# A change to a kernel

A Trainium2 kernel in Tile. Each change is traced through the code before it is run; then its result is given, and at the end why.

## The inputs

From the reference program:

~~~python
kernel_name = 'mk_gnn_preln_d1_gnn_r8_da88e5'
~~~

The reference program's inputs, by name, type and shape:

~~~text
x: float32 [12500, 128]
src: int32 [412500]
dst: int32 [412500]
edge_attr_64: float32 [412500, 64]
L0_gnn_Wn: float32 [128, 128]
L0_gnn_bn: float32 [128]
L0_gnn_Wq: float32 [128, 128]
L0_gnn_bq: float32 [128]
L0_gnn_Wk: float32 [128, 128]
L0_gnn_bk: float32 [128]
L0_gnn_Wv: float32 [128, 128]
L0_gnn_bv: float32 [128]
L0_gnn_We: float32 [64, 128]
L0_gnn_be: float32 [128]
L0_gnn_A1: float32 [384, 128]
L0_gnn_b1: float32 [128]
L0_gnn_A2: float32 [128, 8]
L0_gnn_b2: float32 [8]
L0_gnn_gamma: float32 [128]
L0_gnn_beta: float32 [128]
~~~

## The kernel

This version passes the check below. Parts that the changes do not touch are left out, as marked.

~~~python
from contextlib import ExitStack
from itertools import chain
import concourse.bass as bass
import concourse.tile as tile
from concourse import mybir
from concourse.bass import ds, ts
from concourse.masks import make_identity
from concourse._compat import with_exitstack
FP = mybir.dt.float32
BF = mybir.dt.bfloat16
F16 = mybir.dt.float16
I32 = mybir.dt.int32
U8 = mybir.dt.uint8
F8 = mybir.dt.float8e4
AF = mybir.ActivationFunctionType
ALU = mybir.AluOpType
AX = mybir.AxisListType
ET = mybir.EngineType
PSUM = bass.MemoryType.PSUM
DRAM = bass.MemoryType.DRAM
P = 128
D = 128
DE = 64
H = 8
EPS = 1e-5
SLOPE = 0.2
SUPER = 8
WIN = 42
QUAD = 4
UNIT = (2, 3, 4)
RING = 72
RROWS = 20
UNIT_TILES = 12
LANES = 8
QBLOCKS = 12
TABS = 3
OUT = 128
STR = 5
DIG = 10
PIECE = 100
ROW = 2 * D + 1
MARK = 2048.0
MAGIC = float(3 << 22)
NGRP = 4
AHEAD_GRP = 6
NB = 4
FIRST = 1
BEHIND = 3
AHEAD = 140
LEAD = 4
SURE = 3.75
CHUNKS = ((57, 4), (46, 4), (46, 4), (45, 4), (45, 4), (45, 4), (45, 4), (33, 3), (24, 2), (17, 2))
BECAUSE = "worked out within these bounds on the chip"
def _ceil(a, b):
    return -(-a // b)
def mixed(*jobs):
    jobs = [[g, max(n, 1), 0] for g, n in jobs]
    while jobs:
        job = min(jobs, key=lambda j: (j[2] + 0.5) / j[1])
        try:
            next(job[0])
            job[2] += 1
        except StopIteration:
            jobs.remove(job)
            continue
        yield
def interleave(*jobs):
    for _ in mixed(*jobs):
        pass
def some_steps(job, n):
    for _ in range(n):
        next(job, None)
        yield
class Later:
    def __init__(self):
        self.now = 0
        self.todo = {}
    def after(self, steps, job):
        self.todo.setdefault(self.now + steps, []).append(job)
    def step(self):
        self.now += 1
        for job in self.todo.pop(self.now, []):
            job()
    def rest(self):
        while self.todo:
            self.step()
            yield
@with_exitstack
def kernel_body(ctx: ExitStack, tc: tile.TileContext, n_edges, x, src, dst, ea, w_nv, w_qt, w_kt,
                    w_et, a1, a2, rows, cols, b2, out):
    nc = tc.nc
    NP = x.shape[0]
    NTN = NP // P
    NT = src.shape[1]
    NG = NT // SUPER
    NBIN = DIG * DIG
# ... lines 97 to 100 left out
    for i, (n, _) in enumerate(CHUNKS):
# ... lines 102 to 104 left out
    NC = len(chunks)
# ... lines 106 to 129 left out
    NU = max(units_in)
    def quads_of(ct, nb):
        apart = [(s * ct + a, s * ct + min(a + QUAD, ct)) for s in range(nb) for a in range(0, ct, QUAD)]
        whole = [(a, min(a + QUAD, nb * ct)) for a in range(0, nb * ct, QUAD)]
        return apart if len(apart) == len(whole) else whole
    units = []
    start = 0
    for c, (_, _, ct, _) in enumerate(chunks):
# ... lines 138 to 149 left out
    const = ctx.enter_context(tc.tile_pool(name="const", bufs=1))
    keep = ctx.enter_context(tc.tile_pool(name="keep", bufs=1))
    dram = ctx.enter_context(tc.tile_pool(name="dram", bufs=1, space=DRAM))
    hn_tab = dram.tile([NP, D], FP, name="hn_tab")
    q_tab = dram.tile([NP, 3 * D], BF, name="q_tab")
    kv_tab = dram.tile([NP, 6 * D], BF, name="kv_tab")
    off_d = dram.tile([NT, P], U8, name="off_d")
    pl_d = dram.tile([4 * most_tiles, P], U8, name="pl_d")
    qrow_d = dram.tile([P, NT], I32, name="qrow_d")
    flag_d = dram.tile([P, NT], FP, name="flag_d")
    tab = dram.tile([spare + 8 * STR * P, ROW], FP, name="tab")
    late = ctx.enter_context(tc.tile_pool(name="late", bufs=1))
# ... lines 162 to 165 left out
    def wait_for(ins, other, reason):
        tc.add_manual_dep(ins, other.name, mybir.DependencyInfo(mybir.DependencyClass.Sync, mybir.DependencyReason.DATA),
                          reason=reason)
    def clear_ends(c):
        size = chunks[c][2] * P
        k = size - from_slot[c]
        for b in range(NTN if k > 0 else 0):
            at = base_of[c] + (b + 1) * size
            i = nc.sync.dma_start(out=tab[at - k:at, :].rearrange("(p j) r -> p (j r)", j=2), in_=blank[0:k // 2, :])
            for other in chain(*sent[:c]):
                tc.declare_no_dep(i.ins, other, reason="edges of the chunks before take no slot that is zeroed")
            ends_of[c].append(i.ins)
            yield
    ident = const.tile([P, P], FP, name="ident")
    make_identity(nc, ident)
    ident_b = const.tile([P, P], BF, name="ident_b")
    nc.vector.tensor_copy(ident_b, ident)
    ones = const.tile([P, P], FP, name="ones")
    nc.vector.memset(ones, 1.0)
    scratch = ExitStack()
    once = scratch.enter_context(tc.tile_pool(name="once", bufs=1))
    first = once.tile([P, P], FP, name="first")
# ... lines 188 to 190 left out
    nc.vector.scalar_tensor_tensor(first, ident, MARK, first, op0=ALU.mult, op1=ALU.add)
    first_b = const.tile([P, P], F16, name="first_b")
    nc.vector.tensor_copy(first_b, first)
    rest_b = const.tile([P, P], F16, name="rest_b")
    nc.vector.tensor_sub(rest_b, ones, first)
    def iota(name, n, base, step, mult, kind=FP, p=P, pattern=None):
        i = once.tile([p, n], I32, name=name + "_i")
        nc.gpsimd.iota(i, pattern=pattern or [[step, n]], base=base, channel_multiplier=mult)
        f = const.tile([p, n], kind, name=name)
        nc.vector.tensor_copy(f, i)
        return f
    slot_of = [iota(f"slot_of{c}", ct, 0, 1, ct) for c, (_, _, ct, _) in enumerate(chunks)]
    filled = [late.tile([P, NTN], FP, name=f"filled{c}") for c in range(4)]
    carry = [late.tile([P, NTN], FP, name=f"carry{c}") for c in range(2)]
    hole = late.tile([P, 8], FP, name="hole")
    hole_i = late.tile([P, 8], I32, name="hole_i")
    zeros = late.tile([P, ROW], FP, name="zeros")
    nc.vector.memset(zeros, 0.0)
    shift_of = [late.tile([P, 1], FP, name=f"shift_of{c}") for c in range(2)]
    iota_f = iota("iota_f", P, 1, 1, 0)
    bins_f = iota("bins_f", NBIN, 0, 1, 0)
    bins_b = const.tile([P, NBIN, STR], BF, name="bins_b")
# ... lines 213 to 217 left out
    rows_in = const.tile([STR * DIG, DIG], FP, name="rows_in")
# ... lines 219 to 221 left out
    same = const.tile([STR * DIG, STR], FP, name="same")
    first_row = once.tile([STR * DIG, 1], FP, name="first_row")
# ... lines 224 to 226 left out
    third = const.tile([P, 1], FP, name="third")
# ... lines 228 to 232 left out
    a2_sb = const.tile([P, 32], FP, name="a2_sb")
    nc.vector.memset(a2_sb, 0.0)
    nc.scalar.dma_start(out=a2_sb[:, :H], in_=a2)
    b2_all = const.tile([P, H + 1], FP, name="b2_all")
# ... lines 237 to 240 left out
    w_ea = const.tile([P, 2, D], FP, name="w_ea")
    pools = [ctx.enter_context(tc.tile_pool(name="count", bufs=2)), ctx.enter_context(tc.tile_pool(name="plan", bufs=1)),
             ctx.enter_context(tc.tile_pool(name="ps_c", bufs=1, space=PSUM))]
    beside = []
    def pools_of(c):
        return beside if c == 1 else pools
    ps_t = ctx.enter_context(tc.tile_pool(name="ps_t", bufs=1, space=PSUM))
    t_bank = ps_t.tile([P, 512], FP, name="t_bank")
    with tc.tile_pool(name="bias_row", bufs=1) as bp:
        b2_row = bp.tile([1, 32], FP, name="b2_row")
# ... lines 251 to 257 left out
    beta3 = const.tile([3, D], BF, name="beta3")
# ... lines 259 to 261 left out
    place1 = keep.tile([P, NT], U8, name="place1")
    block = keep.tile([P, NT], U8, name="block")
    base_i = keep.tile([1, NG], I32, name="base_i")
    trips = keep.tile([1, NC + 1], I32, name="trips")
    left = keep.tile([P, 1], FP, name="left")
    nc.vector.memset(left, 0.0)
    t_end = n_edges // P
    live = keep.tile([P, NT - t_end + 1], FP, name="live")
    slots = {}
    bounds = {}
    def index(c):
        g0, n, _, _ = chunks[c]
        t0, m = g0 * SUPER, n * SUPER
        raw_src, raw_dst = (xp.tile([P, most_cols], I32, name=name)[:, :m] for name in ("raw_src", "raw_dst"))
# ... lines 276 to 278 left out
        whole, f, offset = (xp.tile([P, most_cols + STR], FP, name=name)[:, :m] for name in ("whole", "f", "offset"))
# ... lines 280 to 287 left out
        head = xp.tile([1, NG], FP, name="head")
# ... lines 289 to 296 left out
        nc.vector.scalar_tensor_tensor(raw_src, f, float(P), whole, op0=ALU.mult, op1=ALU.add)
        inside = xp.tile([P, most_cols + STR], FP, name="whole")[:, :m]
# ... lines 299 to 312 left out
        for k, at in enumerate(range(0, m, QUAD * P)):
# ... lines 314 to 318 left out
            off_t = xp.tile([P, QUAD, P], U8, name=f"off_t{k % 2}")
# ... lines 320 to 328 left out
    def index_steps(c):
        return 12 + 2 * _ceil(chunks[c][1] * SUPER, QUAD * P)
    def whole_run():
        if t_end < NT:
            e_i = xp.tile([P, NT - t_end], I32, name="e_i")
            nc.gpsimd.iota(e_i, pattern=[[P, NT - t_end]], base=t_end * P, channel_multiplier=1)
            nc.vector.tensor_scalar(live[:, :NT - t_end], e_i, float(n_edges), None, op0=ALU.is_lt)
        bound_i = xp.tile([1, NG], I32, name="bound_i")
        nc.gpsimd.iota(bound_i, pattern=[[AHEAD, NG]], base=FIRST * NB * P - BEHIND * AHEAD - WIN, channel_multiplier=0)
        bounds["all"] = xp.tile([1, NG], FP, name="bound")
        nc.vector.tensor_scalar(bounds["all"], bound_i, float(NP - WIN), None, op0=ALU.min)
# ... lines 340 to 342 left out
    def count(c):
        g0, n, _, _ = chunks[c]
        cp, ip, ps_c = pools_of(c)
        hist = ps_c.tile([P, 512], FP, name="run")
# ... lines 347 to 351 left out
        for p0 in range(first_tile, last_tile, piece):
            w = min(piece, last_tile - p0)
            deep = ip.tile([P, piece if c == 0 else NBIN * STR // 2], FP, name="f" if c == 0 else "deep")
# ... lines 355 to 357 left out
            hi = cp.tile([P, piece], BF, name="hi")
# ... lines 359 to 361 left out
            lo = ip.tile([P, piece], BF, name="lo")
# ... lines 363 to 366 left out
            for t0 in range(0, w, wide):
                groups = _ceil(min(wide, w - t0), STR)
                if c == 0:
                    both = [xp.tile([P, wide * DIG], F16, name=f"one{i}_{t0 // wide % 2}") for i in range(2)]
                else:
                    one = cp.tile([P, NBIN, STR], F16, name="one").rearrange("p a b -> p (a b)")
# ... lines 373 to 387 left out
        below[c] = so = pools_of(c)[1].tile([STR * DIG, STR + 1, DIG], FP, name="below")
# ... lines 389 to 394 left out
    def plan(c):
        ct = chunks[c][2]
        _, ip, ps_c = pools_of(c)
        bank = ps_c.tile([P, 512], FP, name="run")
        tens = ip.tile([P, NBIN * STR // 2], FP, name="deep")[:STR * DIG, 0:NBIN]
# ... lines 400 to 404 left out
        least = ip.tile([P, 2], FP, name="least")
# ... lines 406 to 437 left out
    def values(row, engine, high):
        return nc.values_load_multi_w_load_instructions(
            row, engines=[engine], min_val=0, max_val=high, skip_runtime_bounds_check_because=BECAUSE)[1]
    def place_slots(c):
        g0, n, ct, tiles = chunks[c]
# ... lines 443 to 445 left out
        slots[c] = [late.tile([P, batch], I32, name=f"slots{c % 2}_{k}") for k in range(_ceil(nt, batch))]
        flags = {}
        first_none = max(0, t_end - g0 * SUPER)
        run = ps_c.tile([P, 512], FP, name="run")
        strips = run[:, :STR * NBIN].rearrange("p (b s) -> p b s", s=STR)
        half = DIG // 2
        for a in range(0, DIG, half):
            tens = ip.tile([P, NBIN * STR // 2], FP, name="deep")[:STR * DIG, :]
# ... lines 454 to 465 left out
        def select(t0):
            m = min(STR, nt - t0)
            if t0 % batch == 0:
                w = min(batch, nt - t0)
                near[:] = [cp.tile([P, batch], BF, name="near")]
                nc.vector.tensor_copy(near[0][:, :w], block[:, g0 * SUPER + t0:g0 * SUPER + t0 + w])
            one = cp.tile([P, NBIN, STR], F16, name="one")
            nc.vector.tensor_tensor(
                one[:, :, :m], bins_b[:, :, :m],
                near[0][:, t0 % batch:t0 % batch + m].unsqueeze(1).to_broadcast([P, NBIN, m]), op=ALU.is_equal)
            ones_of[t0] = one[:, :, :m]
        def add(t0, matrix):
            o = ones_of[t0]
            nc.tensor.matmul(strips[:, :, :o.shape[2]], lhsT=matrix, rhs=o, start=False, stop=False, skip_group_check=True)
        to_put = []
        def put_flags():
            for t0, t1, rank in to_put:
                nc.sync.dma_start(out=flag_d[:, g0 * SUPER + t0:g0 * SUPER + t1], in_=rank[:, :t1 - t0])
            to_put.clear()
        def settle(t0, t1):
# ... lines 486 to 490 left out
            rank = cp.tile([P, 8 * STR], FP, name="rank")
# ... lines 492 to 494 left out
            to = cp.tile([P, 8 * STR], FP, name="to")
            if c < NC - 1:
                nxt = chunks[c + 1][2] * P
                far = cp.tile([P, 8 * STR], FP, name="far")
# ... lines 499 to 511 left out
            some = cp.tile([P, 1], FP, name="some")
# ... lines 513 to 516 left out
        for t0 in range(0, nt, STR):
# ... lines 518 to 523 left out
            if t0 == done:
                flags[t0] = cp.tile([P, batch], FP, name="num")
# ... lines 526 to 533 left out
    def ready(c):
        yield from count(c)
        yield from plan(c)
        yield from place_slots(c)
    def ready_steps(c):
        nt = chunks[c][1] * SUPER
        return _ceil(nt, (8 if c == 0 else 5) * STR) + 4 + 2 * _ceil(nt, STR)
    def ready_planned():
        return _ceil(chunks[0][1] * SUPER, 8 * STR) + 3
    def ready_enough():
        return ready_steps(0) - 2 * _ceil(chunks[0][1] * SUPER, STR) + 2 * 8 + 1
    def nodes():
        xts, hns, partss, rests, tpos, hTs, means, sqs, rs, mp = {}, {}, {}, {}, {}, {}, {}, {}, {}, {}
        size = {b: min(NB, NTN - b * NB) for b in range(_ceil(NTN, NB))}
        def load(b):
            n = size[b]
            xts[b] = np_.tile([P, NB, D], FP, name="xt")
            nc.sync.dma_start(out=xts[b][:, :n, :], in_=x_c[:, b * NB:b * NB + n, :])
        def centre(b):
            n, y = size[b], xts[b][:, :size[b], :]
            mean = np_.tile([P, NB], FP, name="mean_n")
            nc.vector.tensor_reduce(mean[:, :n], y, AX.X, ALU.add)
            nc.vector.tensor_scalar(mean[:, :n], mean[:, :n], 1.0 / D, None, op0=ALU.mult)
            nc.vector.tensor_sub(y, y, mean[:, :n].unsqueeze(2).to_broadcast([P, n, D]))
        def square(b):
            n = size[b]
            sqs[b] = np_.tile([P, NB, D], FP, name="sq_n")
            nc.scalar.activation(sqs[b][:, :n, :], xts[b][:, :n, :], AF.Square)
        def spread(b):
            n = size[b]
            var = np_.tile([P, NB], FP, name="var_n")
            nc.vector.tensor_reduce(var[:, :n], sqs.pop(b)[:, :n, :], AX.X, ALU.add)
            rs[b] = np_.tile([P, NB], FP, name="rstd_n")
            nc.vector.tensor_scalar(rs[b][:, :n], var[:, :n], 1.0 / D, EPS, op0=ALU.mult, op1=ALU.add)
        def root(b):
            nc.scalar.activation(rs[b][:, :size[b]], rs[b][:, :size[b]], AF.Sqrt)
        def scale(b):
            n, y = size[b], xts[b][:, :size[b], :]
            r = rs.pop(b)
            nc.vector.reciprocal(r[:, :n], r[:, :n])
            nc.vector.tensor_mul(y, y, r[:, :n].unsqueeze(2).to_broadcast([P, n, D]))
        def turn(b):
            tpos[b] = tps.tile([P, NB, P], FP, name="tp")
            xt = xts.pop(b)
            for j in range(size[b]):
                nc.tensor.transpose(tpos[b][:, j, :], xt[:, j, :], ident)
        def relu(b):
            n = size[b]
            hTs[b] = np_.tile([P, NB, P], FP, name="hT")
            nc.scalar.activation(hTs[b][:, :n, :], tpos.pop(b)[:, :n, :], AF.Relu)
            hns[b] = np_.tile([P, NB, D], FP, name="hn")
            partss[b] = np_.tile([P, NB, 3, 3 * D], BF, name="parts")
        def project(b, j):
            mp[b, j] = mps.tile([P, 4, D], FP, name="mp")
            flat = mp[b, j].rearrange("p a d -> p (a d)")
            nc.tensor.matmul(flat, lhsT=hTs[b][:, j, :], rhs=w_all.rearrange("p a d -> p (a d)"), start=True, stop=False,
                             skip_group_check=True)
            nc.tensor.matmul(flat, lhsT=once3, rhs=bias3, start=False, stop=True, skip_group_check=True)
        def keep_h(b, j):
            nc.scalar.activation(hns[b][:, j, :], mp[b, j][:, 0, :], AF.Copy)
        def upper(b, j):
            nc.scalar.activation(partss[b][:, j, 0, :], mp[b, j][:, 1:4, :].rearrange("p a d -> p (a d)"), AF.Copy)
        def lower(b, j):
            rests[b, j] = rest = np_.tile([P, 3 * D], FP, name="rest")
            nc.vector.tensor_sub(rest, mp.pop((b, j))[:, 1:4, :].rearrange("p a d -> p (a d)"), partss[b][:, j, 0, :])
        def middle(b, j):
            nc.scalar.activation(partss[b][:, j, 1, :], rests[b, j], AF.Copy)
        def lowest(b, j):
            nc.vector.tensor_sub(partss[b][:, j, 2, :], rests.pop((b, j)), partss[b][:, j, 1, :])
        def store(b):
            t0, n = b * NB, size[b]
            parts = partss.pop(b)[:, :n]
            for s in range(3):
                i = nc.sync.dma_start(out=kv_c[:, t0:t0 + n, ts(s, 2 * D)], in_=parts[:, :, s, D:])
                for other in win_loads:
                    tc.declare_no_dep(i.ins, other, reason="windows before lie in nodes that were done by then")
            nc.scalar.dma_start(out=hn_c[:, t0:t0 + n, :], in_=hns.pop(b)[:, :n, :])
            for s in range(3):
                nc.scalar.dma_start(out=q_c[:, t0:t0 + n, ts(s, D)], in_=parts[:, :, s, 0:D])
            stored[0] += n
        when = {}
        def at(t, order, job, *args):
            when.setdefault(t, []).append((order, len(when.get(t, ())), job, args))
# ... lines 617 to 638 left out
    acc = ctx.enter_context(tc.tile_pool(name="acc", bufs=1)).tile([P, NTN, D], FP, name="acc")
    most = late.tile([P, 1], FP, name="most")
    sums = late.tile([P, 1], FP, name="sums")
    less_of = [late.tile([P, NU], FP, name=f"less_of{c}") for c in range(2)]
    nothing = late.tile([P, 1], FP, name="nothing")
    nc.vector.memset(nothing, 1e30)
    sums_of = [late.tile([P, NU], FP, name=f"sums_of{c}") for c in range(2)]
    def sum_chunk(c, most_in):
# ... lines 647 to 650 left out
        if c > 0:
            fade = late.tile([P, 1], FP, name="fade_sums")
# ... lines 653 to 656 left out
        part = late.tile([P, 1], FP, name="part_sums")
# ... lines 658 to 660 left out
    def newest(top_of, old, new, pool):
        top = pool.tile([P, 1], FP, name="top")
        nc.vector.tensor_reduce(top, top_of, AX.X, ALU.max)
        nc.tensor.transpose(t_bank[0:1, 0:P], top, ident)
        top1 = pool.tile([1, 1], FP, name="top1")
        nc.vector.tensor_reduce(top1, t_bank[0:1, 0:P], AX.X, ALU.max)
        nc.tensor.matmul(t_bank[:, 0:1], lhsT=ones[0:1, :], rhs=top1, start=True, stop=True)
        shift = pool.tile([P, 2], FP, name="shift")
# ... lines 669 to 671 left out
        fade = pool.tile([P, 1], FP, name="fade")
        nc.scalar.activation(fade, shift[:, 1:2], AF.Exp, bias=shift[:, 0:1], scale=1.0)
        return fade, shift[:, 0:1]
    rring = ctx.enter_context(tc.tile_pool(name="pr", bufs=1)).tile([P, RROWS, ROW], FP, name="row")
    main = ctx.enter_context(ExitStack())
    p2 = main.enter_context(tc.tile_pool(name="p2", bufs=3))
    p1 = main.enter_context(tc.tile_pool(name="p1", bufs=2))
    ps_row = main.enter_context(tc.tile_pool(name="ps_row", bufs=2, space=PSUM))
    xp = setup.enter_context(tc.tile_pool(name="index", bufs=1))
# ... lines 681 to 683 left out
    np_ = setup.enter_context(tc.tile_pool(name="nodes", bufs=2))
    node_steps = nodes()
    for _ in range(15):
        next(node_steps)
    weights = setup.enter_context(tc.tile_pool(name="weights", bufs=1))
    blank = weights.tile([P, 2 * ROW], FP, name="blank")
    nc.vector.memset(blank, 0.0)
    w_all = weights.tile([P, 4, D], FP, name="w_all")
    bias_all = weights.tile([P, 4, D], FP, name="bias_all")
    bias3 = weights.tile([3, 4 * D], BF, name="bias3")
    once3 = weights.tile([3, P], BF, name="once3")
    nc.vector.memset(once3, 1.0)
    with tc.tile_pool(name="prep", bufs=1) as prep, tc.tile_pool(name="prep_ps", bufs=1, space=PSUM) as pps:
        row_bc = prep.tile([P, 3, D], FP, name="row_bc")
# ... lines 698 to 701 left out
        a1_sb = prep.tile([P, 3, D], FP, name="a1_sb")
        nc.sync.dma_start(out=a1_sb, in_=a1.rearrange("(s p) d -> p s d", p=P))
        wt = prep.tile([P, 3, D], FP, name="wt")
        for i, w in enumerate((w_qt, w_kt, w_et)):
            nc.sync.dma_start(out=wt[:, i, :], in_=w)
        col = prep.tile([P, 3], FP, name="col")
        nc.sync.dma_start(out=col, in_=cols)
        fold = pps.tile([P, 4, D], FP, name="fold")
# ... lines 710 to 714 left out
        colb = prep.tile([P, 3, P], FP, name="colb")
        for i in range(3):
            nc.vector.tensor_copy(colb[:, i, :], col[:, i:i + 1].to_broadcast([P, P]))
        bias_ps = pps.tile([P, D], FP, name="bias_ps")
# ... lines 719 to 724 left out
        mean = prep.tile([P, 4], FP, name="mean_w")
# ... lines 726 to 730 left out
        beta = prep.tile([1, D], FP, name="beta")
        beta_parts = prep.tile([1, 3, D], BF, name="beta_parts")
        nc.scalar.dma_start(out=beta, in_=rows[4:5, :])
        bias_parts = prep.tile([1, 3, 4 * D], BF, name="bias_parts")
# ... lines 735 to 745 left out
    tps = setup.enter_context(tc.tile_pool(name="t_ps", bufs=1, space=PSUM))
    mps = setup.enter_context(tc.tile_pool(name="m_ps", bufs=2, space=PSUM))
    beside += [setup.enter_context(tc.tile_pool(name="count1", bufs=2)), setup.enter_context(tc.tile_pool(name="plan1", bufs=1)),
               setup.enter_context(tc.tile_pool(name="ps_c1", bufs=1, space=PSUM))]
    def nodes_for(g):
        while stored[0] * P < min(NP, FIRST * NB * P + AHEAD * (g - BEHIND)):
            next(node_steps)
    def first_nodes():
        while stored[0] < FIRST * NB and next(node_steps, 0) is None:
            yield
    first_ready = ready(0)
    for _ in indexing:
# ... lines 758 to 761 left out
    interleave((some_steps(first_ready, rest), rest), (first_nodes_done, 24))
    def scatter(c, g, k, row):
        g0 = chunks[c][0]
        m = min(P, n_edges - (g * SUPER + k) * P)
        if m > 0:
            t = (g - g0) * SUPER + k
            assert c < 2 or loaded[0] >= first_unit[c - 1] - 1
            i = nc.gpsimd.indirect_dma_start(
                out=tab[:, :], out_offset=bass.IndirectOffsetOnAxis(ap=slots[c][t // (8 * STR)][:m, t % (8 * STR):t % (8 * STR) + 1], axis=0),
                in_=row[:m, :], in_offset=None)
            for other in [*(sent[c - 1] if c else ()), *sent[c]][1 - LANES:]:
                tc.declare_no_dep(i.ins, other, reason="every edge has a slot of its own")
            for other in loads_of[c - 1] if c else ():
                tc.declare_no_dep(i.ins, other, reason="the edges of a chunk go to its own part of the table and the next")
            for other in chain(*ends_of[c + 1:]):
                tc.declare_no_dep(i.ins, other, reason="edges of the chunks before take no slot that is zeroed")
            if t == 0:
                for other in loads_of[c - 2] if c > 1 else ():
                    wait_for(i.ins, other, "the next part of the table has been read")
                assert c == 0 or c >= TABS or from_slot[c] == chunks[c][2] * P or len(ends_of[c]) == NTN
                for other in ends_of[c] if c < TABS else ():
                    wait_for(i.ins, other, "zeros are written before edges")
            sent[c].append(i.ins)
    halves = SUPER // 2
    loaded = [-1]
    taken = [0]
    def next_bank(c):
        taken[0] += 1
        if c > 0 and taken[0] % 3 == 0:
            return t_bank
        return ps_row.tile([P, 512], FP, name="row_ps")
    def first_stage():
        chunk_of = [c for c, (_, n, _, _) in enumerate(chunks) for _ in range(n)]
        win_v = kv_tab.rearrange("n (s d) -> (n s) d", s=3)
        later = Later()
        got = {}
        state = {}
        def load(g):
            c = chunk_of[g]
            g0, n, _, _ = chunks[c]
            i = g - g0
            ea_g = p2.tile([P, halves * P], FP, name="ea_t")
            nc.sync.dma_start(out=ea_g, in_=ea[g])
            if i % 8 == 0:
                state["bases"] = values(base_i[0:1, g:g + min(8, g0 + n - g)], ET.SP, NP - WIN)
            kv = p2.tile([3 * WIN, 2 * D], BF, name="kv")
            nodes_for(g if c == 0 else NG)
            i = nc.sync.dma_start(out=kv, in_=win_v[ds(state["bases"][i % 8] * 3, 3 * WIN), :])
            win_loads.append(i.ins)
            offs = p2.tile([3 * WIN, SUPER * P], U8, name="offs")
            nc.sync.dma_start(out=offs, in_=off_d[g * SUPER:(g + 1) * SUPER, :].rearrange("t e -> (t e)").unsqueeze(0)
                              .to_broadcast([3 * WIN, SUPER * P]))
            got[g] = ea_g, kv, offs
        def select(g):
            ea_g, kv, offs = got[g]
            sel = p1.tile([3 * WIN, SUPER * P], F8, name="sel")
            for k in range(2):
                part = ts(k, halves * P)
                nc.vector.tensor_scalar(sel[:, part], offs[:, part], third[:3 * WIN, :], None, op0=ALU.is_equal, saturate=False)
            got[g] = ea_g, kv, sel
        def evict(g, k, bank):
            at = (g * halves + k) * 2 % RROWS
            row = rring[:, at:at + 2, :]
            if k % 2 == 0:
                nc.scalar.activation(rring[:, at:at + 4, 0:1].rearrange("p (k b) r -> p k (b r)", b=2),
                                     place1[:, g * SUPER:(g + 1) * SUPER].rearrange("p (b k) -> p k b", b=2)[:, k:k + 2, :],
                                     AF.Copy)
            nc.scalar.activation(row[:, :, 1:ROW], bank, AF.Copy)
            for b in range(2):
                scatter(chunk_of[g], g, b * halves + k, row[:, b, :])
        load(0)
        load(1)
        select(0)
        for g in range(NG):
            for k in range(halves):
                later.step()
                ea_g, kv, sel = got[g]
                bank = next_bank(chunk_of[g]).rearrange("p (b d) -> p b d", b=2)
                nc.tensor.matmul(bank[:, :, 0:D], lhsT=ea_g[:, ts(k, P)], rhs=w_ea, start=True, stop=False,
                                 skip_group_check=True)
                for b in range(2):
                    nc.tensor.matmul(bank[:, b, :], lhsT=sel[:, ts(b * halves + k, P)], rhs=kv, start=False, stop=True,
                                     skip_group_check=True)
                later.after(1, lambda g=g, k=k, bank=bank: evict(g, k, bank))
                if k == 0 and g + 2 < NG:
                    load(g + 2)
                if k == 1 and g + 1 < NG:
                    select(g + 1)
                while chunk_of[g] == 0 and node_at[0] * chunks[0][1] * halves < node_at[1] * (g * halves + k + 1):
                    next(node_steps, None)
                    node_at[0] += 1
                yield
        yield from later.rest()
    def second_stage():
        rows_of, qws, plss, state = {}, {}, {}, {}
        held = pb.tile([P, RING, ROW], FP, name="rows_of")
        held_q = pb.tile([P, QBLOCKS, 3 * D], BF, name="qw")
        state["s_ps"] = ps_s.tile([P, 512], FP, name="s_ps")
        nc.vector.memset(state["s_ps"], 0.0)
        def load(i):
            w = units[i]
            c, b, nb, ct, n = w["c"], w["b"], w["nb"], w["ct"], w["n"]
            assert len(sent[c]) == min((chunks[c][0] + chunks[c][1]) * SUPER, _ceil(n_edges, P)) - chunks[c][0] * SUPER
            loaded[0] = i
            rows_of[i] = held[:, place_of[i]:place_of[i] + n, :]
            at = base_of[c] + b * ct * P
            got = nc.sync.dma_start(out=rows_of[i].rearrange("p (u j) r -> p u j r", u=nb),
                                    in_=tab[at:at + nb * ct * P, :].rearrange("(u p j) r -> p u j r", p=P, u=nb))
            for other in sent[c + 1] if c + 1 < NC else ():
                tc.declare_no_dep(got.ins, other, reason="the edges of a chunk go to its own part of the table and the next")
            for other in chain(sent[c][-2 * LANES:], holes_of[c][-2 * LANES:]):
                wait_for(got.ins, other, "a block's edges are in the table before it is read")
            loads_of[c].append(got.ins)
        def load_q(i):
            b, nb = units[i]["b"], units[i]["nb"]
            qws[i] = held_q[:, q_place[i]:q_place[i] + nb, :]
            nc.sync.dma_start(out=qws[i], in_=q_tab.rearrange("(p t) d -> p t d", p=P)[:, b:b + nb, :])
        def places(i):
            n = units[i]["n"]
            state["turned", i] = bank = next_bank(units[i]["c"] + 1)
            nc.tensor.transpose(bank[:n, 0:P], rows_of[i][:, 0:n, 0:1].rearrange("p j r -> p (j r)"), ident)
        def put_places(i):
            n = units[i]["n"]
            plT = p3.tile([most_tiles, P], U8, name=f"plT{i % 2}")
            nc.scalar.activation(plT[:n, :], state.pop(("turned", i))[:n, 0:P], AF.Copy)
            at = i % 4 * most_tiles
            queue = nc.sync if units[i]["c"] == NC - 1 else nc.scalar
            queue.dma_start(out=pl_d[at:at + n, :], in_=plT[:n, :])
        def spread_places(i):
            n = units[i]["n"]
            plss[i] = p1.tile([P, most_tiles * P], U8, name="pls")
            at = i % 4 * most_tiles
            nc.sync.dma_start(out=plss[i][:, 0:n * P], in_=pl_d[at:at + n, :].rearrange("t e -> (t e)").unsqueeze(0)
                              .to_broadcast([P, n * P]))
        def select(i):
            n = units[i]["n"] * P
            size = QUAD * P if units[i]["c"] < NC - 1 else n
            sel = p1.tile([P, most_tiles * P], F8, name="sel_q")
            for a in range(0, n, size):
                b = min(a + size, n)
                nc.vector.tensor_scalar(sel[:, a:b], plss[i][:, a:b], part1, None, op0=ALU.is_equal, saturate=False)
            plss[i] = sel
        def turn(i, q):
            a, b = units[i]["quads"][q]
            ct = units[i]["ct"]
            h_ps = ps_h.tile([P, QUAD * P], FP, name="h_ps")
# ... lines 908 to 916 left out
        def steep(i, q):
            a, b = units[i]["quads"][q]
            m = b - a
            h_ps = state.pop((i, q))[:, 0:m * P]
            low = p3.tile([P, QUAD * P], FP, name="low")[:, 0:m * P]
            nc.scalar.activation(low, h_ps, AF.Copy, scale=SLOPE)
            nc.vector.tensor_max(rows_of[i][:, a:b, 1:D + 1],
                                 h_ps.rearrange("p (j e) -> p j e", j=m), low.rearrange("p (j e) -> p j e", j=m))
        def heads_of(i):
            n = units[i]["n"]
            for r in range(4):
                nc.tensor.matmul(state["s_ps"][32 * r:32 * (r + 1), 0:n * 32].rearrange("p (t e) -> p t e", t=n), lhsT=a2_sb,
                                 rhs=rows_of[i][:, 0:n, 1 + 32 * r:1 + 32 * (r + 1)], start=True, stop=True,
                                 skip_group_check=True)
        def by_slot(i):
            n = 32 * units[i]["n"]
            state["zt"] = p3.tile([P, most_tiles * 32], FP, name="zt")
            nc.vector.transpose(state["zt"][:, 0:n], state["s_ps"][:, 0:n])
        def scores(i):
            w = units[i]
            c, b, nb, ct, n = w["c"], w["b"], w["nb"], w["ct"], w["n"]
            none = ps.tile([P, most_tiles], FP, name="none")[:, 0:n]
            nc.vector.tensor_tensor(none.rearrange("p (u j) -> p u j", u=nb), slot_of[c].unsqueeze(1).to_broadcast([P, nb, ct]),
                                    filled[c % 4][:, b:b + nb].unsqueeze(2).to_broadcast([P, nb, ct]), op=ALU.is_ge)
            summed = ps.tile([P, most_tiles], FP, name="summed")[:, 0:n]
# ... lines 942 to 945 left out
            state["score", i] = score = ps.tile([P, most_tiles], FP, name="score")
            state["top"] = ps.tile([P, 1], FP, name="top_of")
            nc.vector.tensor_tensor_reduce(score[:, 0:n], summed, none, 1.0, -3e38, op0=ALU.add, op1=ALU.max,
                                           accum_out=state["top"])
        def spread_top(i):
            nc.tensor.matmul(state["s_ps"][:, 0:P], lhsT=state["top"].to_broadcast([P, P]), rhs=ident, is_transpose=True,
                             start=True, stop=True, skip_group_check=True)
        def before(i):
            return less_of[units[i - 1]["c"] % 2][:, units[i - 1]["u"]:units[i - 1]["u"] + 1] if i > 0 else nothing
        def greatest(i):
            c, u = units[i]["c"], units[i]["u"]
            nc.vector.tensor_scalar(state["s_ps"][:, 0:P], state["s_ps"][:, 0:P], -1.0, before(i), op0=ALU.mult, op1=ALU.min,
                                    accum_out=less_of[c % 2][:, u:u + 1])
        def pieces(i):
            w = units[i]
            old = unit_of[w["c"] - 1]
            return w["b"] // old, (w["b"] + w["nb"] - 1) // old - w["b"] // old + 1
        def exponentials(i):
            c, u, n = units[i]["c"], units[i]["u"], units[i]["n"]
            score = state["score", i][:, 0:n]
            less = less_of[c % 2][:, u:u + 1]
            nc.scalar.activation(score, score, AF.Exp, bias=less, accum_out=sums_of[c % 2][:, u:u + 1])
            if c > 0:
                u0, k = pieces(i)
                state["fade", i] = ps.tile([P, UNIT[-1]], FP, name="fade_of")
                nc.scalar.activation(state["fade", i][:, 0:k], less_of[1 - c % 2][:, u0:u0 + k], AF.Exp, bias=less, scale=-1.0)
        def add_weights(c):
            sum_chunk(c, p3.tile([P, NU], FP, name="most_in"))
        def weights(i, q):
            state["w", i, q] = ws = []
            a, b = units[i]["quads"][q]
            for t in range(a, b):
                w = pw.tile([P, P], FP, name="w")
                ws.append(w)
                if units[i]["c"] == NC - 1 and t == b - 1:
                    state["peak", i, q] = w, t
                    continue
                nc.vector.tensor_scalar(w, iota_f, rows_of[i][:, t, 0:1], state["score", i][:, t:t + 1],
                                        op0=ALU.is_equal, op1=ALU.mult)
        def peaks(i, q):
            w, t = state.pop(("peak", i, q))
            nc.scalar.activation(w, iota_f, AF.Abs, bias=rows_of[i][:, t, 0:1], scale=-1.0)
            nc.scalar.activation(w, w, AF.Relu, bias=state["score", i][:, t:t + 1], scale=-4.0)
        def products(i, q):
            ct = units[i]["ct"]
            if q == 0:
                state["o_ps"] = ps_o.tile([P, 512], FP, name="o_ps")
            for t, w in enumerate(state.pop(("w", i, q)), units[i]["quads"][q][0]):
                nc.tensor.matmul(state["o_ps"][:, ts(t // ct, D)], lhsT=w, rhs=rows_of[i][:, t, D + 1:ROW], start=t == 0,
                                 stop=t % ct == ct - 1, skip_group_check=True)
        def add_sums(i):
            w = units[i]
            c, b, nb = w["c"], w["b"], w["nb"]
            state.pop(("score", i))
            if c == 0:
                nc.vector.tensor_copy(acc[:, b:b + nb, :].rearrange("p a d -> p (a d)"), state["o_ps"][:, 0:nb * D])
                return
            fade = state.pop(("fade", i))
            u0, n = pieces(i)
            for k in range(n):
# ... lines 1006 to 1011 left out
        def at(when, turn_, job, *args):
            plan_of.setdefault(when, []).append((turn_, len(plan_of[when]) if when in plan_of else 0, job, args))
        for i, w in enumerate(units):
            c, nq = w["c"], w["nq"]
            qs = range(len(w["quads"]))
            t = 2 * w["start"]
            at(load_at(i), 2, load, i)
            at(max(load_at(i), q_free[i]), 2, load_q, i)
            first = t - 11
            at(first, 3, places, i)
            at(first + 1, 0, put_places, i)
            at(first + (5 if nq > 2 else 4), 0, spread_places, i)
            at(t - 1, 3, select, i)
            for q in qs:
# ... lines 1026 to 1033 left out
            at(t + 3, 2, exponentials, i)
            if w["u"] == units_in[c] - 1 and c < NC - 1:
                at(t + 4, 4, add_weights, c)
            t = 2 * w["start"] + w["lag"]
# ... lines 1038 to 1043 left out
        for when in range(min(plan_of), max(plan_of) + 1):
            for _, _, job, args in sorted(plan_of.get(when, []), key=lambda j: j[:2]):
                job(*args)
            yield
    def ring(size, length, done):
        place, owner, free = [], [None] * size, []
        for i, w in enumerate(units):
            at = place[-1] + length(units[i - 1]) if i else 0
            if at + length(w) > size:
                at = 0
            place.append(at)
            free.append(max((done(units[j]) for j in owner[at:at + length(w)] if j is not None), default=None))
            owner[at:at + length(w)] = [i] * length(w)
        return place, free
    place_of, free_at = ring(RING, lambda w: w["n"], lambda w: 2 * (w["start"] + w["nq"] - 1) + w["lag"])
    q_place, q_free = ring(QBLOCKS, lambda w: w["nb"], lambda w: 2 * (w["start"] + w["nq"]))
    q_free = [-1000 if t is None else t for t in q_free]
    load_times = []
    for i, w in enumerate(units):
        t = 2 * w["start"] - (19 if w["nq"] > 2 else 17)
        t = t if free_at[i] is None else max(t, free_at[i])
        load_times.append(max(t, load_times[-1] + (1 if w["u"] else LEAD + 1)) if i else t)
    def load_at(i):
        return load_times[i]
    def all_sums():
        nu, un = units_in[NC - 1], unit_of[NC - 1]
        most_in = late.tile([P, NU], FP, name="most_in")
        most_of = late.tile([P, nu, un], FP, name="most_of")
        nc.vector.tensor_scalar(most, less_of[(NC - 1) % 2][:, nu - 1:nu], -1.0, None, op0=ALU.mult)
        sum_chunk(NC - 1, most_in)
        nc.vector.tensor_copy(most_of, most_in[:, 0:nu].unsqueeze(2).to_broadcast([P, nu, un]))
        return most_of.rearrange("p u b -> p (u b)")[:, 0:NTN]
    def count_left():
        nc.tensor.matmul(t_bank[:, 0:1], lhsT=ones, rhs=left, start=True, stop=True)
        nc.vector.tensor_scalar(trips[:, NC:NC + 1], t_bank[0:1, 0:1], 0.0, None, op0=ALU.is_gt)
    flag_of = []
    def any_left():
        flag_of.append(nc.values_load(trips[0:1, NC:NC + 1], min_val=0, max_val=1, skip_runtime_bounds_check_because=BECAUSE))
        yield
    def other_edges(most_of):
        with tc.tile_pool(name="others", bufs=1) as op, tc.tile_pool(name="others_ps", bufs=1, space=PSUM) as ops_:
            for arm in tc.Switch(flag_of[0], 2):
                if arm == 0:
                    continue
                with tc.For_i(0, NG, 1) as g:
                    b2_bc = op.tile([P, H], FP, name="b2_bc")
                    nc.sync.dma_start(out=b2_bc, in_=b2.to_broadcast([P, H]))
                    nc.vector.tensor_scalar(b2_bc, b2_bc, bend / H, None, op0=ALU.mult)
                    ea_t = op.tile([P, halves * P], FP, name="ea_t")
                    nc.sync.dma_start(out=ea_t, in_=ea.rearrange("g p f -> p g f")[:, ds(g, 1), :].rearrange("p a f -> p (a f)"))
                    to = op.tile([P, SUPER], I32, name="to_n")
                    nc.sync.dma_start(out=to, in_=dst[:, ds(g * SUPER, SUPER)])
                    qrow = op.tile([P, SUPER], I32, name="qrow_n")
                    nc.sync.dma_start(out=qrow, in_=qrow_d[:, ds(g * SUPER, SUPER)])
                    flag = op.tile([P, SUPER], FP, name="flag")
                    nc.sync.dma_start(out=flag, in_=flag_d[:, ds(g * SUPER, SUPER)])
                    qf = op.tile([P, SUPER], FP, name="qf")
                    nc.vector.tensor_copy(qf, qrow)
                    blk = op.tile([P, SUPER], FP, name="blk")
# ... lines 1103 to 1106 left out
                    pl = op.tile([P, SUPER], FP, name="pl")
                    nc.vector.scalar_tensor_tensor(pl, blk, -float(P), qf, op0=ALU.mult, op1=ALU.add)
                    row_f = op.tile([P, SUPER], FP, name="row_f")
# ... lines 1110 to 1112 left out
                    z = op.tile([P, SUPER, H], FP, name="z_n")
                    v = op.tile([P, SUPER, D], FP, name="v_n")
                    for k in range(SUPER):
                        kv = op.tile([P, 6 * D], BF, name="kv_n")
                        nc.gpsimd.indirect_dma_start(out=kv, out_offset=None, in_=kv_tab[:, :],
                                                     in_offset=bass.IndirectOffsetOnAxis(ap=to[:, k:k + 1], axis=0))
                        qr = op.tile([P, 3 * D], BF, name="qr")
                        nc.gpsimd.indirect_dma_start(out=qr, out_offset=None, in_=q_tab[:, :],
                                                     in_offset=bass.IndirectOffsetOnAxis(ap=qrow[:, k:k + 1], axis=0))
                        whole = op.tile([P, 2 * D], FP, name="whole_n")
# ... lines 1123 to 1129 left out
                        bank = ops_.tile([P, 512], FP, name="bank")
# ... lines 1131 to 1133 left out
                        low = op.tile([P, D], FP, name="low_n")
                        nc.vector.tensor_scalar(low, hid, SLOPE, None, op0=ALU.mult)
                        nc.vector.tensor_max(hid, hid, low)
                        bank = ops_.tile([P, 512], FP, name="bank")
                        nc.tensor.transpose(bank[:, 0:P], hid, ident)
                        hT = op.tile([P, P], FP, name="hT_n")
                        nc.vector.tensor_copy(hT, bank[:, 0:P])
                        bank = ops_.tile([P, 512], FP, name="bank")
# ... lines 1142 to 1144 left out
                    sc = op.tile([P, SUPER], FP, name="sc")
                    nc.vector.tensor_reduce(sc, z, AX.X, ALU.add)
                    nc.vector.tensor_scalar(sc, sc, 1.0 / bend, None, op0=ALU.mult)
                    none = op.tile([P, SUPER], FP, name="none_n")
# ... lines 1149 to 1152 left out
                    part = op.tile([P, 1], FP, name="part_n")
# ... lines 1154 to 1159 left out
                    with tc.For_i(0, NTN, 1) as b:
                        here = op.tile([P, SUPER], FP, name="here")
                        nc.vector.tensor_tensor(here, blk, bins_f[:, ds(b, 1)].to_broadcast([P, SUPER]), op=ALU.is_equal)
                        bank = ops_.tile([P, 512], FP, name="bank")
                        for k in range(SUPER):
                            w = op.tile([P, P], FP, name="w_n")
# ... lines 1166 to 1171 left out
    tiles = []
    spare_rows = rring.rearrange("p j r -> p (j r)")
    early = RROWS * ROW // (2 * NGRP * D)
    def fetch(k, pair):
        t0, n = groups[k]
        tiles.append(pair)
        xt, hn = pair
        nc.sync.dma_start(out=hn, in_=hn_v[:, t0:t0 + n, :])
        nc.sync.dma_start(out=xt, in_=x_v[:, t0:t0 + n, :])
    def fetch_early():
        for k in range(early):
            at = 2 * NGRP * D * k
            fetch(k, [spare_rows[:, at + i * NGRP * D:at + (i + 1) * NGRP * D].rearrange("p (t d) -> p t d", t=NGRP)
                      for i in range(2)])
            yield
# ... lines 1187 to 1189 left out
    first = first_stage()
    for c in range(NC + 1):
# ... lines 1192 to 1215 left out
        if c == 0:
# ... lines 1217 to 1221 left out
            pb = main.enter_context(tc.tile_pool(name="pb", bufs=1))
            ps = main.enter_context(tc.tile_pool(name="ps", bufs=5))
            pq = main.enter_context(tc.tile_pool(name="pq", bufs=4))
            pw = main.enter_context(tc.tile_pool(name="pw", bufs=8))
            p3 = main.enter_context(tc.tile_pool(name="p3", bufs=1))
            ps_h = main.enter_context(tc.tile_pool(name="ps_h", bufs=2, space=PSUM))
            ps_s = main.enter_context(tc.tile_pool(name="ps_s", bufs=1, space=PSUM))
            ps_o = main.enter_context(tc.tile_pool(name="ps_o", bufs=1, space=PSUM))
# ... lines 1230 to 1236 left out
    with tc.tile_pool(name="last", bufs=1, reuse_waits="tile") as lp:
        gamma = lp.tile([P, D], FP, name="gamma")
        ones3 = lp.tile([3, P], BF, name="ones3")
        nc.vector.memset(ones3, 1.0)
        def fetch_late(k):
            fetch(k, [lp.tile([P, NGRP, D], FP, name=f"{v}{k}")[:, :groups[k][1], :] for v in ("xt", "hn")])
# ... lines 1243 to 1251 left out
        rinv = lp.tile([P, 1], FP, name="rinv")
        nc.vector.reciprocal(rinv, t_bank[:, 0:1])
        nc.vector.tensor_scalar(part_of, part_of, rinv, None, op0=ALU.mult)
        var = lp.tile([P, NTN], FP, name="var")
        with tc.tile_pool(name="out_ps", bufs=5, space=PSUM) as ops_:
            for k, ((t0, n), (xt, hn)) in enumerate(zip(groups, tiles)):
# ... lines 1258 to 1261 left out
                bank = ops_.tile([P, NGRP, D], FP, name="out_ps")[:, :n, :]
# ... lines 1263 to 1280 left out
def kernel(x, src, dst, edge_attr_64, **weights):
# ... lines 1282 to 1289 left out
    def columns(v):
        return np.ascontiguousarray(np.pad(v, (0, edges - e)).reshape(edges // P, P).T)
# ... lines 1292 to 1308 left out
    ins = [nc.dram_tensor(f"in_{k}", a.shape, mybir.dt.from_np(a.dtype), kind="ExternalInput").ap()
           for k, a in arrays.items()]
    out = nc.dram_tensor("out", (nodes, D), FP, kind="ExternalOutput").ap()
# ... lines 1312 to 1316 left out
~~~

## The check

Each version is built for the chip and then run in the instruction-level simulator with its race detector on. The run must end, and the outputs must be finite and agree with the reference within bounds. A version can fail by a data race, a semaphore race, a deadlock, NaN or inf, wrong values, a read of memory that it has not written, or a refusal by the build. The simulator fills memory that was never written with NaN and refuses most reads of bytes that still belong to an earlier tile. Tile gives a tile its slot at its first write; tiles of one tag take their slots in the order in which the code first writes them, while other ready work may be reordered; a deadlock over slots is found when the kernel is built. The race detector takes semaphore waits and drains, with what follows from them, as order. Queue order serves between TensorE's matmuls and transposes, except in the row-tile case below; on another engine it does not order a compute instruction's write after an earlier compute instruction's read, whatever the distance. It also counts as data races, when nothing orders them, two engines on one PSUM bank and 32-partition quadrant, reads included; two matmuls from different row tiles of one tiling mode into one bank and quadrant; and two Pool instructions in which different Q7 cores both read or both write the same 16 partitions, the cores being counted from each operand's start partition. A wait on an engine's compute instruction covers its earlier compute instructions. Most reads of SBUF or PSUM bytes last written under another tensor's name are refused, padding included.

## Change 1, to the kernel above

~~~diff
--- before.py
+++ after.py
@@ -829,6 +829,15 @@
             nc.scalar.activation(row[:, :, 1:ROW], bank, AF.Copy)
             for b in range(2):
                 scatter(chunk_of[g], g, b * halves + k, row[:, b, :])
+        def evict_both(both, bank):
+            at = ((both[0][0] * halves + both[0][1]) * 2 + 2) % RROWS if len(both) == 2 or both[0][3] == 0 else                 ((both[0][0] * halves + both[0][1]) * 2 + 1) % RROWS
+            cols = [g * SUPER + b * halves + k for g, k, b, _ in both]
+            step = cols[-1] - cols[0] or 1
+            rows = rring[:, at:at + len(both), :]
+            nc.scalar.activation(rows[:, :, 0], place1[:, cols[0]:cols[-1] + 1:step], AF.Copy)
+            nc.scalar.activation(rows[:, :, 1:ROW], bank[:, both[0][3]:both[-1][3] + 1, :], AF.Copy)
+            for (g, k, b, _), j in zip(both, range(2)):
+                scatter(chunk_of[g], g, b * halves + k, rows[:, j, :])
         load(0)
         load(1)
         select(0)
@@ -836,13 +845,33 @@
             for k in range(halves):
                 later.step()
                 ea_g, kv, sel = got[g]
-                bank = next_bank(chunk_of[g]).rearrange("p (b d) -> p b d", b=2)
-                nc.tensor.matmul(bank[:, :, 0:D], lhsT=ea_g[:, ts(k, P)], rhs=w_ea, start=True, stop=False,
-                                 skip_group_check=True)
-                for b in range(2):
-                    nc.tensor.matmul(bank[:, b, :], lhsT=sel[:, ts(b * halves + k, P)], rhs=kv, start=False, stop=True,
+                if chunk_of[g] == 0:
+                    bank = next_bank(0).rearrange("p (b d) -> p b d", b=2)
+                    nc.tensor.matmul(bank[:, :, 0:D], lhsT=ea_g[:, ts(k, P)], rhs=w_ea, start=True, stop=False,
                                      skip_group_check=True)
-                later.after(1, lambda g=g, k=k, bank=bank: evict(g, k, bank))
+                    for b in range(2):
+                        nc.tensor.matmul(bank[:, b, :], lhsT=sel[:, ts(b * halves + k, P)], rhs=kv, start=False, stop=True,
+                                         skip_group_check=True)
+                    later.after(1, lambda g=g, k=k, bank=bank: evict(g, k, bank))
+                else:
+                    before, bank = state.pop("half", (None, None))
+                    fresh = bank is None
+                    if fresh:
+                        bank = next_bank(chunk_of[g]).rearrange("p (b d) -> p b d", b=2)
+                    other = next_bank(chunk_of[g]).rearrange("p (b d) -> p b d", b=2)
+                    b = k % 2
+                    to = ((b, bank[:, 1, :], fresh), (1 - b, other[:, 0, :], True))
+                    for b, half, start in to:
+                        nc.tensor.matmul(half[:, 0:D], lhsT=ea_g[b * DE:(b + 1) * DE, ts(k, P)],
+                                         rhs=w_ea[b * DE:(b + 1) * DE, b, :], start=start, stop=False, skip_group_check=True)
+                    for b, half, _ in to:
+                        nc.tensor.matmul(half, lhsT=sel[:, ts(b * halves + k, P)], rhs=kv, start=False, stop=True,
+                                         skip_group_check=True)
+                    both = [before, (g, k, k % 2, 1)] if before else [(g, k, k % 2, 1)]
+                    later.after(1, lambda both=both, bank=bank: evict_both(both, bank))
+                    state["half"] = (g, k, 1 - k % 2, 0), other
+                    if (g, k) == (NG - 1, halves - 1):
+                        later.after(1, lambda both=[state["half"][0]], bank=other: evict_both(both, bank))
                 if k == 0 and g + 2 < NG:
                     load(g + 2)
                 if k == 1 and g + 1 < NG:
@@ -1018,7 +1047,7 @@
             at(load_at(i), 2, load, i)
             at(max(load_at(i), q_free[i]), 2, load_q, i)
             first = t - 11
-            at(first, 3, places, i)
+            at(first - 1, 3, places, i)
             at(first + 1, 0, put_places, i)
             at(first + (5 if nq > 2 else 4), 0, spread_places, i)
             at(t - 1, 3, select, i)
~~~

### Trace

1. The hunks, in order.
- Hunk 1 adds `evict_both`: it computes a ring row `at` in `rring`, copies `place1` columns and PSUM halves into `rring` on ScalarE, and calls `scatter`.
- Hunk 2 keeps chunk 0 as it was. For later chunks each trip takes a bank `other`, reuses the previous trip's `other` as `bank`, splits the `ea_g` matmul into two 64-row matmuls, and calls `next_bank` once per trip (twice on the first). It touches the tag `row_ps` (2 slots), `t_bank` and `state["half"]`.
- Hunk 3 moves `places` one step earlier, so it lies two steps ahead of `put_places`; it touches `row_ps` and `t_bank` through `next_bank`.

2. Row tiles. `lhsT=ea_g[b*DE:(b+1)*DE, ...]` and `rhs=w_ea[b*DE:(b+1)*DE, b, :]` both start at partition 0 or 64, which the Trainium skill, "TensorE: Matmul & The Clock Gate", allows as tile rows. The lines that write `w_ea` are left out; the old matmul read the whole tile.
- k=0: `bank[:,1]` from tile 0, `other[:,0]` from tile 64.
- k=1: `bank` (the earlier `other`) `[:,1]` from tile 64; the new `other` from tile 0.
- k=2 uses b=0, and its `bank` had 1-1=0. k=3 uses 1, and its `bank` had 1-0=1. The next group's k=0 uses 0, its `bank` had 0.
Do two row tiles meet in one bank within one fill? No: `b = k % 2` pairs each bank with one tile. Between fills come full-array `sel` matmuls and the evict reads.

3. Written-bits. `other[:,0,0:D]` has `start=True` and clears the bank. The `sel` matmul onto `other[:,0,:]` adds on columns 0:128 and overwrites 128:256. On the next trip `bank[:,1,0:D]` has `start=fresh`=False; columns 256:384 are clear, so it overwrites, and `sel` then adds there and overwrites 384:512. This holds while no other matmul with a start flag enters that bank between the two trips.

4. Ring rows. Chunk 0 has 57 groups; its last trip is n=56*4+3=227, `at`=454%20=14, rows 14 and 15. First new trip n=228: `both=[(57,0,0,1)]`, length 1, fourth field 1, so `at`=457%20=17, reading `bank[:,1:2,:]`. Trip 229: `before` is trip 228, `at`=458%20=18, rows 18:20. Trip 230: 460%20=0. The group total is 57+46+46+45*4+33+24+17=403; the last trip is n=1611, pair at (3220+2)%20=2, final single at 3224%20=4. Paired `at` is always even and at most 18, so the slice stays inside RROWS=20.

5. Columns of `place1`. Trip k=1: cols g*8+4 and g*8+5, step 1. Trip k=2: `before`=(g,1,0) gives g*8+1, then g*8+2. Trip k=0 of g+1: (g,3,0) gives g*8+3, then g*8+8, step 5, and the slice holds exactly two. Each of the eight tiles per group is scattered once: 0; 4,5; 1,2; 6,7; 3.

6. Scatter order. The first scatter of chunk 1 is t=0. For later chunks the pair is the old chunk's tile 3 and then t=0, so the `if t == 0` waits still fall on the chunk's first scatter. The old chunk's last scatter is traced at `later.step()` of the second trip of the next chunk, one trip later than before. `load` asserts `len(sent[c])` is complete. `load_times` adds `LEAD + 1` before a chunk's first unit, which suggests slack; the interleaving lines 1192 to 1215 are left out, so this stays open.

7. Life of a bank. `other`, taken at trip n, is written at n, written at n+1, and read by `evict_both` at the start of trip n+2, before that trip's `next_bank`. Across every `yield` after trip n two banks are live: `other` of n-1 (awaiting evict) and `other` of n (half full). In the old code one bank was live across a yield. For `c > 0`, `next_bank` gives `t_bank` when `taken[0] % 3 == 0` and a `row_ps` tile otherwise, so the supply is three banks in rotation.

8. First stage alone. Takes O1,O2,O3 rotate; when On is taken, On-2 has just been evicted and On-1 is live. Three banks suffice. The first trip takes two after the evict of trip 227, which also fits.

9. `places` takes from the same rotation: `bank = next_bank(units[i]["c"] + 1)`. Sequence of takes: On-1, On, P, On+1. P shares its bank with On-2, already evicted. On+1 shares its bank with On-1, evicted at the start of trip n+1, just before the take. On+2 shares with On, evicted at the start of trip n+2. On+3 shares with P's position: takes are P, On+1, On+2, then On+3 at index P+3. `put_places` must be traced before trip n+3.

10. Correction to step 9, with indices: On-1=j, On=j+1, P=j+2, On+1=j+3, On+2=j+4, On+3=j+5. Residues modulo 3 of j+3 and j match, as stated. After P the live set at trip n+1 is On, P, On+1: three banks. At trip n+2, On is evicted and On+2 takes its residue, with P possibly live: again three. The pattern t, row, row means two `row_ps` takes per cycle, and a row tile three takes back is always released in program order. So slots fit provided `put_places` follows within two first-stage trips.

11. Hunk 3 stretches P's life to two second-stage steps (`first - 1`, turn 3, to `first + 1`, turn 0). A unit occupies two steps per quad: `t = 2 * w["start"]`. Chunk 1 has 46*4=184 first-stage trips beside the units of chunk 0, whose 4 tiles per block over up to 100 blocks give about 100 quads, about 200 steps. The ratio is near one trip per step, so two steps hold about two trips; three would need a ratio above 1. Chunk 0 itself runs before any second stage. For 45/4, 33/3, 24/2 and 17/2 the ratios are 180/200, 132/200, 96/150, 68/100, all under one. These are estimates from NBIN=100.

12. Two `places` close together: On-1, On, P1, P2 would put P2 on On-1's bank before its evict. Units are at least four steps apart when nq is 2 or more, and with a ratio near 0.65 a trip falls between them. A unit of one quad at a chunk's end, or a chunk boundary where the first stage pauses, could break this: on `t_bank` it overwrites live rows, on `row_ps` the transpose waits for an evict that needs only earlier TensorE work, which resolves.

13. Does `places` read `rows_of[i]` after its load is traced? `load_at` is 2*start-19 or -17, raised by `free_at[i]` and by the chain `load_times[-1]` plus 1, or plus `LEAD + 1` for a chunk's first unit. `places` now sits at 2*start-12, turn 3, after load's turn 2. For nq≤2, -17+5=-12 is exactly met. `free_at` with RING=72 and units of 12 tiles is the done time of the unit six back, start-18 quads+2, plus `lag`: 2*start-32+lag; `lag` is left out.

14. Other users of `t_bank`: `count_left` writes `t_bank[:,0:1]` with `start=True`. Its call site is left out; a half-full bank there lives longer than before, but a pending full bank was exposed in the same way.

15. Weighing. No printed line gives a certain fault. The riskiest new access is the second fill of a bank from a 64-row tile, closed by `b = k % 2`, and the rotation closed by `later.step()` preceding `next_bank`. Possible faults in order: the `len(sent[c])` assert, an overwrite of `t_bank`, a late load under `places`. The forecast is a pass, with moderate confidence.

Verdict before the run: it passes the check (chance of passing: 57 in 100).

### Result

The version passed the check.

## Why change 1 passed

A near version failed with a data race:

~~~text
PsumBankConflict: PSUM bank conflict (core 0): PE WRITE(row_ps_7521) and the earlier PE WRITE(row_ps_7521) both use PSUM bank 3, partitions 0-31, and nothing orders them: the earlier instruction is PE instruction #2578 and engine PE is only synchronized with PE instructions through #2576. PSUM collision: two Tensor Engine matmuls from different row tiles (stationary operands at SBUF partitions 64 and 0, tiling mode 64x128) write the same PSUM bank quadrant (partitions 0-127 and 0-127) without ordering. The PE array runs different row tiles of one tiling mode concurrently; on trn2 this is NRT error 1004 (PSUM_COLLISION) at 4 or more fp32 columns per matmul and silently wrong sums at 1-2 colum [cut]
~~~

From that version to this one (the hunks that bear on the fault; one other is left out):

~~~diff
--- before.py
+++ after.py
@@ -866,20 +855,22 @@
                     later.after(1, lambda g=g, k=k, bank=bank: evict(g, k, bank))
                 else:
-                    upper, bank = state.pop("half", (None, None))
+                    before, bank = state.pop("half", (None, None))
                     fresh = bank is None
                     if fresh:
                         bank = next_bank(chunk_of[g]).rearrange("p (b d) -> p b d", b=2)
                     other = next_bank(chunk_of[g]).rearrange("p (b d) -> p b d", b=2)
-                    to = ((bank[:, 1, :], fresh), (other[:, 0, :], True))
-                    for b, (half, start) in enumerate(to):
+                    b = k % 2
+                    to = ((b, bank[:, 1, :], fresh), (1 - b, other[:, 0, :], True))
+                    for b, half, start in to:
                         nc.tensor.matmul(half[:, 0:D], lhsT=ea_g[b * DE:(b + 1) * DE, ts(k, P)],
                                          rhs=w_ea[b * DE:(b + 1) * DE, b, :], start=start, stop=False, skip_group_check=True)
-                    for b, (half, _) in enumerate(to):
+                    for b, half, _ in to:
                         nc.tensor.matmul(half, lhsT=sel[:, ts(b * halves + k, P)], rhs=kv, start=False, stop=True,
                                          skip_group_check=True)
-                    later.after(1, lambda up=upper, low=(g, k, 0), bank=bank: evict_both(up, low, bank))
-                    state["half"] = (g, k, 1), other
+                    both = [before, (g, k, k % 2, 1)] if before else [(g, k, k % 2, 1)]
+                    later.after(1, lambda both=both, bank=bank: evict_both(both, bank))
+                    state["half"] = (g, k, 1 - k % 2, 0), other
                     if (g, k) == (NG - 1, halves - 1):
-                        later.after(1, lambda up=(g, k, 1), bank=other: evict_both(up, None, bank))
+                        later.after(1, lambda both=[state["half"][0]], bank=other: evict_both(both, bank))
                 if k == 0 and g + 2 < NG:
                     load(g + 2)
~~~

The weak point is a bank filled over two trips: `other[:, 0, :]` on one trip, then `bank[:, 1, :]` on the next. Each half gets a 64-row matmul whose `lhsT=ea_g[b * DE:(b + 1) * DE, ...]` starts at partition 0 or 64.

The deciding rule is in the message and in the Trainium skill, "PSUM — Partial Sum Buffer": matmuls from different row tiles of one tiling mode may not write one bank and quadrant without synchronization.

The near version took `b` from `enumerate(to)`, so `other` always came from partition 64 and `bank` from partition 0. A carried bank thus received both tiles. The message names partitions 64 and 0 on `row_ps_7521`; the only printed 64-row matmuls into one such tile are the write to `other[:, 0]` and the next trip's write to `bank[:, 1]`, so these are the pair. The two `sel` matmuls queued between them gave the detector no order.

`b = k % 2` with `(1 - b, other[:, 0, :], True)` closes this. `other` gets tile index 1, 0, 1, 0 for k = 0 to 3, and the next trip's `b` is 1, 0, 1, 0. The two tiles of one trip go to different banks. A refill from the other tile is ordered through the ScalarE read in `evict_both`. On a chip: not run.

The trace in hindsight. Step 2 decided it: `b = k % 2` keeps each bank on one row tile. Of the two things it lists between fills, the evict read gives the order; the near run shows that `sel` matmuls do not.

Step 13 is false in "-17+5=-12 is exactly met": `LEAD + 1` is added to `load_times[-1]`, the previous unit's time. An unraised load at -17 stands five steps ahead of `places` at -12.

Steps 4 (403 groups), 6, 11, 12, 13 and 14 rested on left-out lines or estimates. For these inputs, the result settles the `len(sent[c])` assert and the late load.

To carry over. When a matmul is split into 64-row tiles and a PSUM bank is carried from one loop trip to the next, list the start partition of `lhsT` for every write to that bank across trips. Two different starts in one tiling mode that write the same quadrant of that bank need a wait or an explicit drain between them; other matmuls queued in between did not count as order here.
